# A change to a kernel

A Trainium2 kernel in raw Bass. Each change is traced through the code before it is run; then its result is given, and at the end why.

## The inputs

From the reference program:

~~~python
kernel_name = 'mk_prb_d1_jaxref_r4_77c99b'
_drawn_inputs = setup_inputs
def setup_inputs(seed: int=0):
    np.random.seed(seed)
    _w = jnp.asarray
    def _L0_attn_setup():
        import jax, jax.numpy as jnp
        import numpy as np
        B, N, D = (2, 512, 256)
        H, WS = (16, 128)
        DH = D // H
        HALF = WS // 2
        key = jax.random.key(seed)
        ks = jax.random.split(key, 5)
        return {'x': jax.random.normal(ks[0], (B, N, D), dtype=jnp.float32), 'Wqkv': jax.random.normal(ks[1], (D, 3 * D), dtype=jnp.float32) * 0.02, 'bqkv': jax.random.normal(ks[2], (3 * D,), dtype=jnp.float32) * 0.02, 'Wout': jax.random.normal(ks[3], (D, D), dtype=jnp.float32) * 0.02, 'bout': jax.random.normal(ks[4], (D,), dtype=jnp.float32) * 0.02}
    _L0_attn_in = _L0_attn_setup()
    def _L0_ffn_setup():
        import jax, jax.numpy as jnp
        import numpy as np
        NEG_INF = -1e+30
        def _moe_forward(x, router_w, router_b, w1, b1, w2, b2, top_k=2):
            B, S, D = x.shape
            E = router_w.shape[1]
            logits = jnp.einsum('bsd,de->bse', x, router_w) + router_b
            top_vals, top_idx = jax.lax.top_k(logits, top_k)
            keep = jax.nn.one_hot(top_idx, E, dtype=logits.dtype).sum(-2) > 0
            sparse_logits = jnp.where(keep, logits, NEG_INF)
            gating = jax.nn.softmax(sparse_logits, axis=-1)
            xf = x.reshape(-1, D)
            gf = gating.reshape(-1, E)
            h = jax.nn.relu(jnp.einsum('td,edh->eth', xf, w1) + b1[:, None, :])
            y = jnp.einsum('eth,ehd->etd', h, w2) + b2[:, None, :]
            out = jnp.einsum('etd,te->td', y, gf)
            return out.reshape(B, S, D)
        key = jax.random.key(seed)
        ks = jax.random.split(key, 5)
        B, S, D, E, H = (2, 512, 256, 8, 1024)
        scale = 0.02
        return {'x': jax.random.normal(ks[0], (B, S, D), dtype=jnp.float32), 'router_w': jax.random.normal(ks[1], (D, E), dtype=jnp.float32) * scale, 'router_b': jnp.zeros((E,), dtype=jnp.float32), 'w1': jax.random.normal(ks[2], (E, D, H), dtype=jnp.float32) * scale, 'b1': jnp.zeros((E, H), dtype=jnp.float32), 'w2': jax.random.normal(ks[3], (E, H, D), dtype=jnp.float32) * scale, 'b2': jnp.zeros((E, D), dtype=jnp.float32)}
    _L0_ffn_in = _L0_ffn_setup()
    _d = {'L0_attn_x': _L0_attn_in['x'], 'L0_attn_Wqkv': _L0_attn_in['Wqkv'], 'L0_attn_bqkv': _L0_attn_in['bqkv'], 'L0_attn_Wout': _L0_attn_in['Wout'], 'L0_attn_bout': _L0_attn_in['bout'], 'L0_ffn_router_w': _L0_ffn_in['router_w'], 'L0_ffn_router_b': _L0_ffn_in['router_b'], 'L0_ffn_w1': _L0_ffn_in['w1'], 'L0_ffn_b1': _L0_ffn_in['b1'], 'L0_ffn_w2': _L0_ffn_in['w2'], 'L0_ffn_b2': _L0_ffn_in['b2']}
    _x0 = _d['L0_attn_x']
    _d['L0_attn_x'] = jax.random.normal(jax.random.fold_in(jax.random.key(seed), 1), (8, 512, 256), dtype=_x0.dtype)
    del _x0
    return _d
def setup_inputs(seed=0):
    import zlib
    import numpy as np
    out = dict(_drawn_inputs(seed))
    spreads = {'L0_ffn_router_b': (0.0, 0.303), 'L0_ffn_b1': (0.0, 0.537), 'L0_ffn_b2': (0.0, 0.1)}
    factors = {'L0_attn_Wqkv': 6.085, 'L0_attn_bqkv': 7.665, 'L0_attn_Wout': 5.009, 'L0_attn_bout': 2.933}
    for name, (base, spread) in spreads.items():
        noise = np.random.default_rng([zlib.crc32(name.encode()), seed]).standard_normal(out[name].shape)
        drawn = base * np.exp(spread * noise) if base else spread * noise
        out[name] = jnp.asarray(drawn.astype(out[name].dtype))
    for name, factor in factors.items():
        out[name] = (out[name] * factor).astype(out[name].dtype)
    return out
~~~

## The kernel

This version passes the check below. Parts that the changes do not touch are left out, as marked.

~~~python
import math
from contextlib import ExitStack
import concourse.bass as bass
from concourse import mybir
from concourse.alu_op_type import AluOpType as ALU
F32 = mybir.dt.float32
F32R = mybir.dt.float32r
I32 = mybir.dt.int32
U32 = mybir.dt.uint32
ACT = mybir.ActivationFunctionType
AX = mybir.AxisListType.X
P = 128
B, N, D = 8, 512, 256
T = B * N
H, DH = 16, 16
HALF = 64
E, F = 8, 1024
DC = D // P
FC = F // P
TB = N // P
NT = T // P
HC = P // DH
# ... lines 23 to 34 left out
SENT = -(-2 * NT // (B - 2))
LAST_SENT = 2 * NT - SENT * (B - 3)
# ... lines 37 to 39 left out
ds = bass.ds
# ... lines 41 to 46 left out
START = 1
def start(eng, sems):
    for sem in sems:
        eng.sem_inc(sem, START)
def load_stack(sp, g, b, n):
    q_st, k_st = g.q_heads, g.k_st
    src, c = (b, n * 2 * GP // HC) if n < GROUPS else (b + 1, 0)
    a, ring = n * GP % (HC // 2), n % 2
    for h in range(2):
        for at, q, k in ((0, g.hi_rows, g.hi_rows), (1, g.hi_rows, g.lo_rows), (2, g.lo_rows, g.hi_rows)):
            rows = slice(h * HALF + at * DH, h * HALF + (at + 1) * DH)
            sp.dma_start(q_st[rows, ring, :, h].bitcast(F32),
                         q[ds(src, 1), 0, c, h, :, a:a + GP].rearrange("b r a n -> (b r) a n")
                         ).then_inc(g.s_stack[ring], 16)
            sp.dma_start(k_st[rows, ring].bitcast(F32),
                         k[ds(src, 1), 1, c, h, :, a:a + GP].rearrange("b r a n -> (b r) a n")
                         ).then_inc(g.s_stack[ring], 16)
def norm_project(nc, g):
    with ExitStack() as ctx:
        def sb(name, shape, dt=F32):
            return ctx.enter_context(nc.sbuf_tensor(name, shape, dt))
# ... lines 68 to 71 left out
        ps = ctx.enter_context(nc.psum_tensor("ps_project", [P, 8, 512], F32))
# ... lines 73 to 120 left out
        bank_t, bank_qk, bank_v = (0, 1), (2, 3), 4
        qk_hi = g.pool[:, 0:2 * 2 * DC * N].rearrange("p (r m n) -> p r m n", r=2, m=2 * DC)
        qk_lo = g.pool[:, 2 * 2 * DC * N:4 * 2 * DC * N].rearrange("p (r m n) -> p r m n", r=2, m=2 * DC)
        x_rows = g.x.rearrange("b (t p) d -> b p t d", p=P)
        xn_rows = g.xn_dram.rearrange("(b t p) d -> b p t d", t=TB, p=P)
        QK0 = START + 1
        def more(b, ahead):
            return not isinstance(b, int) or b + ahead < B
        def each_batch(eng, batch):
            with eng.Fori(0, B // 2 - 1) as pair:
                for par in range(2):
                    batch(2 * pair + par, par)
            for par in range(2):
                batch(B - 2 + par, par)
        def v_tiles(n):
            return ps[:, bank_v + 2 * n:bank_v + 2 * n + 2, 0:D].rearrange("p t (c d) -> p t c d", c=DC)
        with nc.Block() as block:
            @block.sync
            def _(sp):
                start(sp, by["sp"])
                start(sp, g.s_stack)
                def load(b, par):
                    sp.dma_start(x[:, par], x_rows[ds(b, 1)].rearrange("b p t d -> (b p) t d")
# ... lines 144 to 151 left out
                def store_xn(b, par):
                    sp.dma_start(xn_rows[ds(b, 1)].rearrange("b p t d -> (b p) t d"),
# ... lines 154 to 158 left out
                def batch(b, par):
                    for half in range(2):
                        m = slice(half * DC, (half + 1) * DC)
                        sp.wait_ge(s_qklo, 4 * b + DC * half + DC + QK0)
                        sp.sem_inc(g.tick, 1)
                        for split, of in ((g.hi_dram, qk_hi), (g.lo_dram, qk_lo)):
                            sp.dma_start(split[ds(b, 1), m].rearrange("b m p n -> (b p) m n"),
                                         of[:, par, m]).then_inc(s_qkstore[par], 16)
                        if half == 0 and more(b, 1):
                            sp.wait_ge(s_xn, b + 2 + START)
                            sp.sem_inc(g.tick, 1)
                            if more(b, 3):
                                sp.wait_ge(s_x, 16 * b + 48 + START)
                                sp.sem_inc(g.tick, 1)
                                load(b + 3, 1 - par)
                            sp.wait_ge(s_xnout, 16 * b + 16 + START)
                            sp.sem_inc(g.tick, 1)
                            store_xn(b + 1, 1 - par)
                with sp.Fori(0, B // 2 - 2) as pair:
                    for par in range(2):
                        batch(2 * pair + par, par)
                for par in range(2):
                    sp.wait_ge(s_qkstore[par], 32 * (B - 4) + START)
# ... lines 182 to 184 left out
                batch(B - 4, 0)
                load_stack(sp, g, 0, 0)
                batch(B - 3, 1)
                load_stack(sp, g, 0, 1)
                batch(B - 2, 0)
                batch(B - 1, 1)
                sp.wait_ge(s_table, 16 + START)
                sp.wait_ge(s_xnout, 16 * B + START)
                for par in range(2):
                    sp.wait_ge(s_qkstore[par], 32 * B + START)
# ... lines 195 to 233 left out
            def _(v):
                start(v, by["v"])
                v.sem_inc(s_qklo, 1)
                def statistics(b, ring):
# ... lines 238 to 242 left out
                    v.sem_inc(g.tick, 1)
# ... lines 244 to 248 left out
                def inverse_root(b, fresh=False):
                    if not fresh:
                        v.wait_ge(s_xn, b + START)
                        v.sem_inc(g.tick, 1)
# ... lines 253 to 265 left out
                def lo_of_tokens(b, ring):
                    for c in range(DC):
                        v.wait_ge(s_hi, 2 * b + c + 1 + START)
                        v.tensor_tensor(xt_lo[:, ring, c], ps[:, bank_t[c], :], xt_hi[:, ring, c].bitcast(F32),
# ... lines 270 to 283 left out
                def batch(b, par):
                    for m in range(2 * DC):
# ... lines 286 to 288 left out
                        v.scalar_tensor_tensor(out=qk_lo[:, par, m].bitcast(F32R), in0=ps[:, bank_qk[m % 2], :],
# ... lines 290 to 300 left out
                    lg_ps = ps[:, bank_v:bank_v + TB, D:D + 2 * E]
# ... lines 302 to 305 left out
                    v.tensor_tensor(g.logits[:, ds(b * TB, TB), :], lg_ps[:, :, 0:E], lg[:], ALU.add
                                    ).then_inc(s_lgout, 1)
                each_batch(v, batch)
                v.wait_ge(s_lgout, B + START)
            @block.scalar
            def _(act):
# ... lines 312 to 315 left out
                def hi_of_tokens(b, ring):
                    for c in range(DC):
                        act.wait_ge(s_tr, 2 * b + c + 1 + START)
                        act.activation(xt_hi[:, ring, c], ps[:, bank_t[c], :], ACT.Copy).then_inc(s_hi, 1)
                def norm(b, ring, fresh=False):
                    act.wait_ge(s_rstd, b + 1 + START)
                    if not fresh:
                        act.wait_ge(s_tr, 2 * b - 2 + START)
                        act.sem_inc(g.tick, 1)
# ... lines 325 to 339 left out
                def batch(b, par):
                    for m in range(2 * DC):
# ... lines 342 to 344 left out
                        if m == 0:
                            act.wait_ge(s_qkstore[par], 32 * (b - par) + START)
                            act.sem_inc(g.tick, 1)
                        act.activation(qk_hi[:, par, m].bitcast(F32R), ps[:, bank_qk[m % 2], :], ACT.Identity,
# ... lines 349 to 359 left out
            def _(pe):
                start(pe, by["pe"])
                pe.wait_ge(s_ident, 2 + START)
                def transpose_tokens(b, ring):
                    pe.wait_ge(s_xn, b + 1 + START)
                    for c in range(DC):
                        for t in range(TB):
                            ins = pe.transpose(ps[:, bank_t[c], t * P:(t + 1) * P],
# ... lines 368 to 371 left out
                def values(b, hi, lo, t):
                    n = 0
                    for c in range(DC):
                        for xx, w, end in ((hi, w_hi, WIDE), (hi, w_lo, 3 * D), (lo, w_hi, WIDE)):
                            ins = pe.matmul(ps[:, bank_v + t, 0:end - 2 * D], xx[:, c, t * P:(t + 1) * P],
                                            w[:, c, 2 * D:end], start=(n == 0), stop=(n == 5),
                                            skip_group_check=True)
# ... lines 379 to 381 left out
                def batch(b, par):
                    hi, lo = xt_hi[:, par], xt_lo[:, par]
                    pe.wait_ge(s_lo, 2 * b + 2 + START)
                    pe.sem_inc(g.tick, 1)
                    for m in range(2 * DC):
                        pe.wait_ge(s_qklo, 4 * b + m - 1 + QK0)
                        n = 0
                        for c in range(DC):
                            for w, xx in ((w_hi, hi), (w_hi, lo), (w_lo, hi)):
                                ins = pe.matmul(ps[:, bank_qk[m % 2], :], w[:, c, m * P:(m + 1) * P],
# ... lines 392 to 394 left out
                        if m == 1:
                            pe.wait_ge(s_vlo, 2 * b + START)
                            pe.sem_inc(g.tick, 1)
# ... lines 398 to 405 left out
def attend(nc, g):
    with ExitStack() as ctx:
        def sb(name, shape, dt=F32):
            return ctx.enter_context(nc.sbuf_tensor(name, shape, dt))
# ... lines 410 to 416 left out
        ps = ctx.enter_context(nc.psum_tensor("ps_attend", [P, 8, 512], F32))
        wo_hi = sb("wo_hi", [P, DC, D], F32R)
        wo_lo = sb("wo_lo", [P, DC, D], F32R)
# ... lines 420 to 435 left out
        part = sb("part", [P, 2, 2, NT])
        expert_f = sb("expert_f", [P, STEPS])
        pick, rest, tied, both = g.pick, g.rest, g.tied, g.both
        in_tile, count, through, earlier, placed, passed = (
            g.in_tile, g.count, g.through, g.earlier, g.placed, g.passed)
# ... lines 441 to 444 left out
        xb = sb("xb", [P, TB, D])
        low = sb("low", [P, WT, TB])
        total = sb("total", [P, DC, TB, HC])
        inv_s = sb("inv_s", [P, TB, HC])
        inv = sb("inv", [P, TB, HC, DH])
        inv_t = sb("inv_t", [P, N])
        pt = sb("pt", [P, 2, 2, SPAN], F32R)
        a_hi = sb("a_hi", [P, DC, N], F32R)
        a_lo = sb("a_lo", [P, DC, N], F32R)
# ... lines 454 to 458 left out
        s_xb = sem("s_xb", "sp")
        s_out = sem("s_out", "sp")
# ... lines 461 to 480 left out
        s_inv = sem("s_inv", "pool")
        s_invs = sem("s_invs", "act")
        s_a = sem("s_a", "v")
        s_ahi = sem("s_ahi", "pool")
        s_alo = sem("s_alo", "pool")
        s_proj = sem("s_proj", "pe")
        s_done = sem("s_done", "v")
        s_biased = sem("s_biased", "pool")
        s_entry = sem("s_entry", "pool")
        s_rows = sem("s_rows", "sp")
        s_sent = ctx.enter_context(nc.semaphore("s_sent"))
        bank_s, bank_t, bank_o, bank_m = ((0, 1), (2, 3)), (4, 5), 6, 7
        heads = DC * HC
        x_rows = g.x.rearrange("b (t p) d -> b p t d", p=P)
        out_rows = g.out.rearrange("b (t p) d -> b p t d", p=P)
        def at_tile(i):
            return slice(W * i, W * i + (P if i == TB - 1 else W))
        def each_batch(eng, batch):
            batch(0, True, False)
            with eng.Fori(1, B - 1) as b:
                batch(b, False, False)
            batch(B - 1, False, True)
        with nc.Block() as block:
            @block.sync
            def _(sp):
                start(sp, by["sp"])
                sp.dma_start(wo_raw, g.Wout.rearrange("(c p) n -> p c n", p=P)).then_inc(s_in, 16)
                sp.dma_start(b_o[:], g.bout.partition_broadcast(P)).then_inc(s_in, 16)
                sp.dma_start(b_v[:], g.bqkv[2 * D:3 * D].rearrange("(c p) -> p c", p=P),
                             allow_slow_non_contiguous=True).then_inc(s_in, 16)
                def next_stack(b, n):
                    sp.wait_ge(s_s, heads * b + 2 * GP * (n - 1) + START)
                    sp.sem_inc(g.tick, 1)
                    load_stack(sp, g, b, n)
                def batch(b, first, last=False):
                    next_stack(b, 2)
                    next_stack(b, 3)
                    if not first:
                        sp.wait_ge(s_done, 2 * b + START)
# ... lines 520 to 532 stand in the diff
                                     ).then_inc(s_rows, 16)
                        for half in range(2):
                            m = slice(half * FC // 2, (half + 1) * FC // 2)
                            sp.wait_ge(s_vm, heads * b + HC * (half + 1) + START)
                            sp.dma_start(g.w2_of(b - 1)[:, m],
                                         g.w2[ds(b - 1, 1)].rearrange("e (m p) d -> (e p) m d", p=P)[:, m]
                                         ).then_inc(s_wload, 16)
# ... lines 540 to 546 stand in the diff
                        next_stack(b, 5)
                batch(0, True)
                with sp.Fori(1, B - 1) as b:
                    batch(b, False)
                batch(B - 1, False, True)
                sp.wait_ge(s_rows, 16 + START)
                sp.wait_ge(s_out, 16 * B + START)
                sp.wait_ge(s_wload, 32 * (E - 1) + 16 + START)
            @block.gpsimd
            def _(pool):
                start(pool, by["pool"])
                def copy_entries(b, sent):
                    tiles = ds((b - 2) * SENT, sent)
                    pool.tensor_copy(entry[:, 0:sent], g.entry[:].rearrange("p t k w -> p (t k) w")[:, tiles, :]
                                     ).then_inc(s_entry, 1)
                    pool.tensor_copy(entry_at[:, 0:sent], g.entry_at[:].rearrange("p t k -> p (t k)")[:, tiles]
                                     ).then_inc(s_entry, 1)
                    pool.wait_ge(s_entry, 2 * b - 2 + START)
                    pool.sem_inc(g.tick, 1)
                def send(at):
                    pool.indirect_dma_start(
                        g.table_dram, bass.IndirectOffsetOnAxis(ap=entry_at[:, at:at + 1], axis=0),
                        entry[:, at, :], None, bounds_check=SLOTS - 1, oob_is_err=False).then_inc(s_sent, 16)
                def repeat_inverse(u):
                    pool.wait_ge(s_rec, u + 1 + START)
                    pool.sem_inc(g.tick, 1)
                    pool.tensor_copy(inv[:], inv_s[:].unsqueeze(3).to_broadcast([P, TB, HC, DH])).then_inc(s_inv, 1)
                def split_output(u, c, fresh):
                    pool.wait_ge(s_a, u + 1 + START)
                    pool.sem_inc(g.tick, 1)
                    if not fresh:
                        pool.wait_ge(s_proj, u - c + START)
                        pool.sem_inc(g.tick, 1)
                    pool.tensor_copy(a_hi[:, c], inv_t[:]).then_inc(s_ahi, 1)
                    pool.wait_ge(s_ahi, u + 1 + START)
                    pool.sem_inc(g.tick, 1)
                    pool.tensor_tensor(a_lo[:, c], inv_t[:], a_hi[:, c].bitcast(F32), ALU.subtract).then_inc(s_alo, 1)
                def batch(b, first, last):
                    second = isinstance(b, int) and b == 1
                    for n in range(heads):
                        m, j, ring = heads * b + n, n % HC, n % 2
                        if not (first and n < 2):
                            pool.wait_ge(s_pv, m - 1 + START)
                            pool.sem_inc(g.tick, 1)
                        old = DH * ((j - 2) % HC)
                        pool.memset(v_m[:, ring, :, :, old:old + DH].rearrange("p h t d -> p (h t) d").bitcast(F32), 0.0)
                        pool.tensor_copy(v_m[:, ring, :, :, DH * j:DH * (j + 1)].rearrange("p h t d -> p (h t) d"),
                                         g.v_chunk(b, n // HC)[:, :, DH * j:DH * (j + 1)]
                                         ).then_inc(s_vm, 1)
                        if j == HC - 1:
                            repeat_inverse(2 * b + n // HC)
                        if j == 1 and not (first and n == 1):
                            split_output(2 * b + n // HC - 1, (n // HC - 1) % DC, first)
                        if second and n == heads - 1:
                            pool.wait_ge(s_placed, 1 + START)
                        if not first and not second:
                            sent = LAST_SENT if last else SENT
                            if n == 2:
                                copy_entries(b, sent)
                            if 2 <= n <= sent // 2 + 1:
                                send(2 * n - 4)
                                send(2 * n - 3)
                            if n == sent // 2 + 2 and sent % 2:
                                send(sent - 1)
# ... lines 611 to 623 stand in the diff
                batch(0, True, False)
                batch(1, False, False)
                with pool.Fori(2, B - 1) as b:
                    batch(b, False, False)
                batch(B - 1, False, True)
                split_output(2 * B - 1, DC - 1, False)
            @block.vector
            def _(v):
                start(v, by["v"])
                def mask(b, k, half, fresh=False):
                    m, ring = heads * b + k, k % WT
                    if half == 0:
                        v.wait_ge(s_s, m + 1 + START)
                        if not fresh:
                            v.wait_ge(s_t, 2 * (m - WT + 1) + START)
                            v.sem_inc(g.tick, 1)
                    for i in (2 * half, 2 * half + 1):
                        cols = at_tile(i)
                        bank = bank_s[k % 2][i // 2]
                        ins = v.tensor_tensor_reduce(
                            out=wt[:, ring, cols], in0=ps[:, bank, cols.start % 512:(cols.stop - 1) % 512 + 1],
                            in1=edge[:] if i == TB - 1 else band[:], scale=1.0, scalar=FAR, op0=ALU.add, op1=ALU.min,
                            accum_out=low[:, ring, i:i + 1])
                        if i % 2:
                            ins.then_inc(s_low, 1)
                def lo_of_weights(b, k, h):
                    m, (hi, lo) = heads * b + k, (pt[:, k % 2, 0], pt[:, k % 2, 1])
                    f, l = h * 512, min(SPAN, h * 512 + 512)
                    v.wait_ge(s_phi, 2 * m + h + 1 + START)
                    v.tensor_tensor(lo[:, f:l], ps[:, bank_t[h], 0:l - f], hi[:, f:l].bitcast(F32),
                                    ALU.subtract).then_inc(s_plo, 1)
                def invert(b, c, fresh):
                    u = 2 * b + c
                    v.wait_ge(s_exp, heads * b + HC * (c + 1) + START)
                    if not fresh:
                        v.wait_ge(s_inv, u + START)
                    v.reciprocal(inv_s[:], total[:, c]).then_inc(s_rec, 1)
                def normalise(u):
                    v.wait_ge(s_pv, HC * (u + 1) + START)
                    v.wait_ge(s_invs, u + 1 + START)
                    v.tensor_tensor(inv_t[:], ps[:, bank_o, :], inv_t[:], ALU.mult).then_inc(s_a, 1)
                def add_projected(b, h, bank=bank_m):
                    v.wait_ge(s_biased, b + 1 + START)
                    v.wait_ge(s_proj, 2 * b + h + 1 + START)
                    v.tensor_tensor(xb[:, 2 * h:2 * h + 2], ps[:, bank, :].rearrange("p (t d) -> p t d", d=D),
                                    xb[:, 2 * h:2 * h + 2], ALU.add).then_inc(s_done, 1)
# ... lines 670 to 672 left out
                def find_top(n, part):
                    left = g.logits if n == 0 else rest
                    if part == 0:
# ... lines 676 to 678 left out
                    elif part == 1:
# ... lines 680 to 694 left out
                def count_tokens():
                    v.wait_ge(s_count, 2 + START)
                    v.tensor_copy(in_tile, ps[:, bank_m, 0:NT * E].rearrange("p (t e) -> p t e", e=E))
                    v.tensor_copy(count, ps[:, bank_m, NT * E:2 * NT * E].rearrange("p (t e) -> p e t", e=E)
# ... lines 699 to 731 left out
                    v.tensor_reduce(slot[:].rearrange("p k t -> p (k t)"), placed.rearrange("p k t e -> p (k t) e"),
                                    AX, ALU.add).then_inc(s_rank, 1)
                def write_entries():
                    v.wait_ge(s_rank, 12 + START)
                    v.tensor_copy(row_i[:], slot[:]).then_inc(s_rank, 1)
                    v.wait_ge(s_rank, 13 + START)
                    v.tensor_scalar(part_i[:, 0], row_i[:], P.bit_length() - 1, None, ALU.arith_shift_right)
                    v.tensor_scalar(part_i[:, 1], row_i[:], P - 1, None, ALU.bitwise_and).then_inc(s_rank, 1)
                    v.wait_ge(s_rank, 14 + START)
                    v.tensor_copy(part[:], part_i[:]).then_inc(s_rank, 1)
                    v.wait_ge(s_rank, 15 + START)
                    v.scalar_tensor_tensor(out=g.entry_at[:].rearrange("p t k -> p k t"), in0=part[:, 1],
                                           scalar=float(HT), in1=part[:, 0], op0=ALU.mult, op1=ALU.add)
                    v.wait_ge(s_ratio, 1 + START)
                    v.tensor_scalar(denom[:], ratio[:], 1.0, None, ALU.add).then_inc(s_rank, 1)
                    v.wait_ge(s_rank, 16 + START)
                    v.reciprocal(gate[:], denom[:]).then_inc(s_rank, 1)
                    v.wait_ge(s_rank, 17 + START)
                    v.tensor_copy(g.entry[:, :, 0, 1], gate[:])
                    v.tensor_tensor(g.entry[:, :, 1, 1], ratio[:], gate[:], ALU.mult)
                    v.tensor_copy(g.entry[:, :, :, 0].bitcast(I32), g.token.unsqueeze(2).to_broadcast([P, NT, 2])
                                  ).then_inc(s_placed, 1)
                def name_steps():
                    v.tensor_tensor(passed, g.step_iota.unsqueeze(2).to_broadcast([P, STEPS, E]),
                                    steps_end[:].unsqueeze(1).to_broadcast([P, STEPS, E]), ALU.is_ge
                                    ).then_inc(s_rank, 1)
                    v.wait_ge(s_rank, 18 + START)
                    v.tensor_reduce(expert_f[:], passed, AX, ALU.add).then_inc(s_rank, 1)
                    v.wait_ge(s_rank, 19 + START)
                    v.tensor_scalar(g.step_expert[:], expert_f[:], float(E - 1), None, ALU.min)
                for k in range(WT - 1):
                    for half in range(2):
                        mask(0, k, half, True)
                def batch(b, first, last):
                    second = isinstance(b, int) and b == 1
                    for n in range(heads):
                        if n % HC == HC - 1:
# ... lines 769 to 776 stand in the diff
                        if first and n == 14:
                            count_tokens()
                        if second and n == 3:
                            place_experts()
                        if second and n == 5:
                            place_tokens()
                        if second and n == 11:
                            write_entries()
                        if second and n == 13:
                            name_steps()
                        for half in range(2):
                            lo_of_weights(b, n, half)
                            if not (last and n + 3 >= heads):
                                mask(b, n + 3, half, first and n == 0)
                        if first and n == 3:
                            v.wait_ge(s_wohi, 1 + START)
                            v.tensor_tensor(wo_lo[:], wo_raw, wo_hi[:].bitcast(F32), ALU.subtract
                                            ).then_inc(s_wolo, 1)
                            v.wait_ge(s_bias, 1 + START)
                            v.tensor_tensor(b_o[:], b_o[:], ps[:, bank_m, 0:D], ALU.add).then_inc(s_bo, 1)
                batch(0, True, False)
                batch(1, False, False)
                with v.Fori(2, B - 1) as b:
                    batch(b, False, False)
                batch(B - 1, False, True)
                normalise(2 * B - 1)
                add_projected(B - 1, 0)
                add_projected(B - 1, 1, bank_t[0])
            @block.scalar
            def _(act):
                start(act, by["act"])
                def exponentials(b, k, half):
                    m, c, j, ring = heads * b + k, k // HC % DC, k % HC, k % WT
                    if j == 0 and half == 0 and k:
                        act.wait_ge(s_rec, 2 * b + k // HC - 1 + START)
                    act.wait_ge(s_low, 2 * m + half + 1 + START)
# ... lines 813 to 818 left out
                def hi_of_weights(b, k, fresh):
                    m = heads * b + k
                    if not fresh:
                        act.wait_ge(s_pv, m - 1 + START)
                    for h in range(2):
                        act.wait_ge(s_t, 2 * m + h + 1 + START)
                        f, l = h * 512, min(SPAN, h * 512 + 512)
                        act.activation(pt[:, k % 2, 0, f:l], ps[:, bank_t[h], 0:l - f], ACT.Copy).then_inc(s_phi, 1)
                def inverse_out(u, fresh):
# ... lines 828 to 830 left out
                    act.activation(inv_t[:, HALF:N], ps[:, bank_m, 0:N - HALF], ACT.Copy)
                    act.activation(inv_t[:, 0:HALF], ps[:, bank_m, N - HALF:N], ACT.Copy).then_inc(s_invs, 1)
# ... lines 833 to 835 left out
                def batch(b, first, last):
                    for n in range(heads):
                        hi_of_weights(b, n, first and n < 2)
                        if not (last and n + 1 >= heads):
                            exponentials(b, n + 1, 1)
                        if n % HC == 0 and not (first and n == 0):
                            inverse_out(2 * b + n // HC - 1, first and n == HC)
                        if first and n == 13:
                            act.wait_ge(s_gap, 1 + START)
                            act.activation(ratio[:], ratio[:], ACT.Exp).then_inc(s_ratio, 1)
                        if first and n == 2:
                            act.wait_ge(s_in, 48 + START)
                            act.activation(wo_hi[:], wo_raw, ACT.Copy).then_inc(s_wohi, 1)
                        if not (last and n + 2 >= heads):
                            exponentials(b, n + 2, 0)
                each_batch(act, batch)
                inverse_out(2 * B - 1, False)
            @block.tensor
            def _(pe):
                start(pe, by["pe"])
                def scores(b, k, fresh=False):
                    m, ring = heads * b + k, k % 2
# ... lines 858 to 865 left out
                    for i in range(TB - 1):
                        pe.matmul(ps[:, bank_s[ring][i // 2], W * (i % 2):W * (i % 2) + W],
                                  q[:, P * (i + 1):P * (i + 2)], kk[:, P * i:P * i + W], start=True, stop=True)
                    out = ps[:, bank_s[ring][1], W:W + P]
                    pe.matmul(out, q[:, N:N + P], kk[:, N - P:N], start=True, stop=False)
                    pe.matmul(out, q[:, 0:P], kk[:, 0:P], start=False, stop=True).then_inc(s_s, 1)
                def transposes(b, k, fresh):
                    m, ring = heads * b + k, k % WT
                    pe.wait_ge(s_exp, m + 1 + START)
                    order = (2 * W + P, 3 * W, 0, P, W, W + P, 2 * W)
                    for n, f in enumerate(order):
                        if n % TB == 0 and not fresh:
                            pe.wait_ge(s_plo, 2 * m + n // TB - 1 + START)
                        ins = pe.transpose(ps[:, bank_t[n // TB], n % TB * P:(n % TB + 1) * P],
                                           wt[:, ring, f:f + P], g.ident[:])
                        if n == TB - 1 or n == len(order) - 1:
                            ins.then_inc(s_t, 1)
                def weighted_values(b, k):
                    m, j, ring = heads * b + k, k % HC, k % 2
                    pe.wait_ge(s_vm, m + 1 + START)
                    pe.wait_ge(s_plo, 2 * m + 2 + START)
                    if j == 0:
                        pe.wait_ge(s_a, 2 * b + k // HC + START)
                    hi, lo = pt[:, ring, 0], pt[:, ring, 1]
                    for t, (a, z, o) in enumerate(((3 * HALF, 3 * P, 0), (3 * P, 5 * P, HALF),
                                                   (5 * P, 7 * P, 3 * HALF), (0, 3 * HALF, 5 * HALF))):
                        for p, (vv, w) in enumerate(((0, hi), (0, lo), (1, hi))):
                            rows = P if j == 0 and p == 0 else max(80, DH * (j + 1))
                            ins = pe.matmul(ps[0:rows, bank_o, o:o + z - a], v_m[:, ring, vv, t, 0:rows], w[:, a:z],
                                            start=(j == 0 and t == 0 and p == 0),
                                            stop=(j == HC - 1 and t == TB - 1 and p == 2),
                                            skip_group_check=True)
                    ins.then_inc(s_pv, 1)
                def transpose_inverse(u):
                    pe.wait_ge(s_inv, u + 1 + START)
                    for i in range(TB):
# ... lines 902 to 921 stand in the diff
                pe.wait_ge(s_in, 48 + START)
                for c in range(DC):
                    ins = pe.matmul(ps[:, bank_m, 0:D], b_v[:, c:c + 1].to_broadcast([P, P]), wo_raw[:, c, :],
                                    start=(c == 0), stop=(c == DC - 1))
                ins.then_inc(s_bias, 1)
                def batch(b, first, last):
                    for n in range(heads):
                        after_first = not (first and n == 0)
                        transposes(b, n, not after_first)
                        if n % HC == 0 and after_first:
                            transpose_inverse(2 * b + n // HC - 1)
                        if not (last and n + 3 >= heads):
# ... lines 934 to 941 stand in the diff
                            pe.wait_ge(s_invs, 1 + START)
                            pe.matmul(ps[:, bank_m, 0:NT * E], g.before, sel, start=True, stop=True).then_inc(s_count, 1)
                            pe.matmul(ps[:, bank_m, NT * E:2 * NT * E], g.ones, sel, start=True, stop=True,
                                      skip_group_check=True).then_inc(s_count, 1)
                each_batch(pe, batch)
# ... lines 947 to 953 stand in the diff
            return ctx.enter_context(nc.sbuf_tensor(name, shape, dt))
        by = {"sp": [], "pool": [], "v": [], "act": [], "pe": []}
        def sem(name, engine):
            by[engine].append(ctx.enter_context(nc.semaphore(name)))
            return by[engine][-1]
        def dma_sem(name):
            return ctx.enter_context(nc.semaphore(name))
        ps = ctx.enter_context(nc.psum_tensor("ps_experts", [P, 8, 512], F32))
        w1_hi = sb("w1_hi", [P, DC, F], F32R)
        w1_lo = sb("w1_lo", [P, DC, F], F32R)
        w2_hi = sb("w2_hi", [P, FC, D], F32R)
        w2_lo = sb("w2_lo", [P, FC, D], F32R)
        b1 = sb("b1_s", [P, E * FC])
        b2 = sb("b2_s", [P, E, D])
        index = sb("index", [P, RING, 2], U32)
        target = sb("target", [P, 2], U32)
        xg = sb("xg", [P, RING, 2, D])
        xt_hi = sb("xgt_hi", [P, DC, ROWS], F32R)
        xt_lo = sb("xgt_lo", [P, DC, ROWS], F32R)
        hid = sb("hid", [P, 2, 2, ROWS])
        h_hi = sb("h_hi", [P, FC, ROWS], F32R)
        h_lo = sb("h_lo", [P, FC, ROWS], F32R)
        gated_b2 = sb("gated_b2", [P, 2, D])
        y = sb("y", [P, 2, D])
        s_b1 = sem("s_b1", "sp")
        s_b2 = sem("s_b2", "sp")
        s_last = sem("s_last", "sp")
        s_landed = sem("s_landed", "sp")
        s_xz = sem("s_xz", "v")
        s_idx = sem("s_idx", "pool")
        s_g = [dma_sem("s_g0"), dma_sem("s_g1")]
        s_tr = sem("s_tr4", "pe")
        s_xhi = sem("s_xhi", "act")
        s_xlo = sem("s_xlo", "v")
        s_w1hi = sem("s_w1hi", "act")
        s_w1lo = sem("s_w1lo", "v")
# ... lines 990 to 1001 left out
        bank_h, bank_t, bank_y = (0, 1, 2, 3), 4, (5, 6)
        FG, MG = F // 2, FC // 2
        out_tokens = g.out.rearrange("b n d -> (b n) d")
        def expert_of(eng, s):
            return eng.value_load(g.step_expert[0:1, ds(s, 1)], min_val=0, max_val=E - 1)
        with nc.Block() as block:
            @block.sync
            def _(sp):
# ... lines 1010 to 1017 left out
                sp.sem_inc(s_landed, 2)
            @block.gpsimd
            def _(pool):
                start(pool, by["pool"])
                def gather(s, row_step, ring):
                    pool.tensor_copy(index[:, ring], g.rows[:, ds(2 * row_step, 2), 0].bitcast(U32)).then_inc(s_idx, 1)
                    pool.wait_ge(s_idx, s + 1 + START)
                    pool.sem_inc(g.tick, 1)
# ... lines 1026 to 1035 left out
                with pool.Fori(0, STEPS // RING) as trip:
                    for turn in range(RING):
                        s = RING * trip + turn
                        pool.tensor_copy(target[:], g.rows[:, ds(2 * s, 2), 0].bitcast(U32)).then_inc(s_target, 1)
                        pool.wait_ge(s_target, s + 1 + START)
                        pool.sem_inc(g.tick, 1)
                        pool.wait_ge(s_y, s + 1 + START)
                        pool.sem_inc(g.tick, 1)
# ... lines 1044 to 1048 left out
                        for h in range(2):
                            pool.wait_ge(s_g[h], 16 * s + 48)
                            pool.sem_inc(g.tick, 1)
                        pool.wait_ge(s_tr, s + 1 + START)
                        pool.sem_inc(g.tick, 1)
                        gather(s + 3, (s + 3) % STEPS, turn)
                        for h in range(2):
                            pool.wait_ge(s_sum[h], 16 * s + 16)
                            pool.sem_inc(s_summed if h else g.tick, 1)
# ... lines 1058 to 1060 left out
            def _(v):
# ... lines 1062 to 1072 left out
                def lo_of_rows(s):
                    v.wait_ge(s_xhi, s + 1 + START)
                    v.tensor_tensor(xt_lo[:].rearrange("p c n -> p (c n)"), ps[:, bank_t, :],
# ... lines 1076 to 1085 left out
                first = expert_of(v, 0)
                lo_of_w1(0, first, 0)
                lo_of_rows(0)
                lo_of_w1(0, first, 1)
                lo_of_w2(0, first, 0)
                with v.Fori(0, STEPS // RING) as trip:
                    for turn in range(RING):
# ... lines 1093 to 1100 left out
                        v.sem_inc(g.tick, 1)
# ... lines 1102 to 1108 left out
                        v.sem_inc(g.tick, 1)
                        for h in range(2):
                            ins = v.scalar_tensor_tensor(
                                out=y[:, h], in0=ps[:, bank_y[h], 0:D], scalar=g.rows[:, ds(2 * s + h, 1), 1],
# ... lines 1113 to 1115 left out
            def _(act):
# ... lines 1117 to 1123 left out
                def hi_of_rows(s):
                    act.wait_ge(s_tr, s + 1 + START)
                    act.sem_inc(g.tick, 1)
                    act.activation(xt_hi[:].rearrange("p c n -> p (c n)"), ps[:, bank_t, :], ACT.Copy
                                   ).then_inc(s_xhi, 1)
                def hidden(s, e, n):
                    act.wait_ge(s_l1, 4 * s + n + 1 + START)
                    act.sem_inc(g.tick, 1)
                    act.wait_ge(s_h, (4 * s + n - 1 if n > 1 else 4 * s) + START)
                    act.sem_inc(g.tick, 1)
                    for j in range(2):
                        ins = act.activation(hid[:, n % 2, j], ps[:, bank_h[n], j * ROWS:(j + 1) * ROWS],
                                             ACT.Relu, bias=b1[:, ds(e * FC + 2 * n + j, 1)])
                    ins.then_inc(s_hid, 1)
                def gated_bias(s, e):
                    act.wait_ge(s_b2, 16 + START)
                    act.wait_ge(s_y, s + START)
                    act.sem_inc(g.tick, 1)
                    for h in range(2):
                        ins = act.activation(gated_b2[:, h], b2[:, ds(e, 1), :], ACT.Copy,
                                             scale=g.rows[:, ds(2 * s + h, 1), 1])
                    ins.then_inc(s_gated, 1)
                first = expert_of(act, 0)
                hi_of_w1(first, 0)
                hi_of_rows(0)
                hi_of_w1(first, 1)
                hi_of_w2(first, 0)
                act.wait_ge(s_b1, 16 + START)
                with act.Fori(0, STEPS // RING) as trip:
                    for turn in range(RING):
# ... lines 1154 to 1161 left out
                        act.sem_inc(g.tick, 1)
# ... lines 1163 to 1167 left out
                        act.sem_inc(g.tick, 1)
                        hi_of_w2(e_next, 0)
            @block.tensor
            def _(pe):
                start(pe, by["pe"])
                def transpose_rows(s, ring):
# ... lines 1174 to 1176 left out
                    for c in range(DC):
                        for h in range(2):
                            ins = pe.transpose(ps[:, bank_t, (c * 2 + h) * P:(c * 2 + h + 1) * P],
# ... lines 1180 to 1182 left out
                with pe.Fori(0, STEPS // RING) as trip:
                    for turn in range(RING):
# ... lines 1185 to 1187 left out
                        for m in range(FC):
# ... lines 1189 to 1191 left out
                            for c in range(DC):
                                for w, xx in ((w1_hi, xt_hi), (w1_hi, xt_lo), (w1_lo, xt_hi)):
                                    ins = pe.matmul(ps[:, bank_h[m // 2], m % 2 * ROWS:(m % 2 + 1) * ROWS],
# ... lines 1195 to 1201 left out
                        for m in range(FC):
# ... lines 1203 to 1206 left out
                            for h in range(2):
                                for k, (a, w) in enumerate(((h_hi, w2_hi), (h_lo, w2_hi), (h_hi, w2_lo))):
                                    ins = pe.matmul(ps[:, bank_y[h], 0:D], a[:, m, h * P:(h + 1) * P], w[:, m, :],
# ... lines 1210 to 1212 left out
def build(nc, g):
    with ExitStack() as ctx:
        def sb(name, shape, dt=F32):
            return ctx.enter_context(nc.sbuf_tensor(name, shape, dt))
        g.xn_dram = nc.dram_tensor("xn_rows", (T, D), F32).ap()
        g.hi_dram = nc.dram_tensor("qk_hi", (B, 2 * DC, P, N), F32).ap()
        g.lo_dram = nc.dram_tensor("qk_lo", (B, 2 * DC, P, N), F32).ap()
# ... lines 1220 to 1224 left out
        start = g.spare - B * per_batch
# ... lines 1226 to 1229 left out
        def carve(*shape, dt=F32):
            nonlocal at
            size = math.prod(shape)
            flat = g.pool[:, at:at + size] if dt is F32 else g.pool[:, at:at + size].bitcast(dt)
# ... lines 1234 to 1240 left out
        g.late, g.ones, g.before = carve(P), carve(P), carve(P)
# ... lines 1242 to 1245 left out
        g.rest, g.tied, g.both = g.placed[:, 0], g.placed[:, 1], carve(NT, E)
        g.in_tile, g.earlier = carve(NT, E), carve(NT, E)
        g.count, g.through = carve(E, NT), carve(E, NT)
# ... lines 1249 to 1254 left out
        def v_chunk(b, c):
            return g.pool[:, ds(b * per_batch + start + c * per_chunk, per_chunk)].rearrange("p (h d) -> p h d", d=P)
        def v_of(b, split, t):
            return g.pool[:, ds(b * per_batch + start, per_batch)].rearrange(
                "p (c s t d) -> p s t c d", c=DC, s=2, t=TB)[:, split, t:t + 2]
        def w1_of(e):
            return g.pool[:, ds(e * per_expert, DC * F)].rearrange("p (c f) -> p c f", c=DC)
        def w2_of(e):
            return g.pool[:, ds(e * per_expert + DC * F, FC * D)].rearrange("p (m d) -> p m d", m=FC)
        g.v_of, g.v_chunk, g.w1_of, g.w2_of = v_of, v_chunk, w1_of, w2_of
        g.tick = ctx.enter_context(nc.semaphore("tick"))
# ... lines 1266 to 1284 left out
def kernel(**inputs):
# ... lines 1286 to 1292 left out
    g.out = nc.dram_tensor("out", (B, N, D), F32, kind="ExternalOutput").ap()
# ... lines 1294 to 1296 left out
~~~

## The check

Each version is built for the chip and then run in the instruction-level simulator with its race detector on. The run must end, and the outputs must be finite and agree with the reference within bounds. A version can fail by a data race, a semaphore race, a deadlock, NaN or inf, wrong values, a read of memory that it has not written, or a refusal by the build. The simulator fills memory that was never written with NaN and refuses most reads of bytes that still belong to an earlier tile. The race detector takes semaphore waits and drains, with what follows from them, as order. Queue order serves between TensorE's matmuls and transposes, except in the row-tile case below; on another engine it does not order a compute instruction's write after an earlier compute instruction's read, whatever the distance. It also counts as data races, when nothing orders them, two engines on one PSUM bank and 32-partition quadrant, reads included; two matmuls from different row tiles of one tiling mode into one bank and quadrant; and two Pool instructions in which different Q7 cores both read or both write the same 16 partitions, the cores being counted from each operand's start partition. A wait on an engine's compute instruction covers its earlier compute instructions. Most reads of SBUF or PSUM bytes last written under another tensor's name are refused, padding included.

## Change 1, to the kernel above

~~~diff
--- before.py
+++ after.py
@@ -520,13 +520,17 @@
                         sp.sem_inc(g.tick, 1)
                         sp.dma_start(out_rows[ds(b - 1, 1)].rearrange("b p t d -> (b p) t d"), xb[:]
                                      ).then_inc(s_out, 16)
+                    if not last:
+                        next_stack(b, 4)
+                    if not first:
+                        sp.wait_ge(s_out, 16 * b + START)
+                        sp.sem_inc(g.tick, 1)
+                    sp.dma_start(xb[:], x_rows[ds(b, 1)].rearrange("b p t d -> (b p) t d")).then_inc(s_xb, 16)
+                    if not first:
                         sp.wait_ge(s_wload, 32 * b - 32 + START)
                         sp.sem_inc(g.tick, 1)
                         sp.dma_start(g.w1_of(b - 1), g.w1[ds(b - 1, 1)].rearrange("e (c p) f -> (e p) c f", p=P)
                                      ).then_inc(s_wload, 16)
-                        sp.wait_ge(s_out, 16 * b + START)
-                        sp.sem_inc(g.tick, 1)
-                    sp.dma_start(xb[:], x_rows[ds(b, 1)].rearrange("b p t d -> (b p) t d")).then_inc(s_xb, 16)
                     if last:
                         sp.wait_ge(s_sent, 16 * 2 * NT)
                         sp.dma_start(g.rows[:], g.table_dram.rearrange("(p h) w -> p h w", p=P)
@@ -540,7 +544,6 @@
                         sp.wait_ge(s_done, 2 * b + 2 + START)
                         sp.dma_start(out_rows[ds(b, 1)].rearrange("b p t d -> (b p) t d"), xb[:]).then_inc(s_out, 16)
                     else:
-                        next_stack(b, 4)
                         if not first:
                             sp.dma_start(g.w2_of(b - 1), g.w2[ds(b - 1, 1)].rearrange("e (m p) d -> (e p) m d", p=P)
                                          ).then_inc(s_wload, 16)
@@ -611,13 +614,12 @@
                             if n == heads - 2 and not last:
                                 pool.wait_ge(s_sent, 16 * SENT * (b - 1))
                                 pool.sem_inc(g.tick, 1)
-                        if n == heads - TB:
+                        if n == heads - 3:
                             if first:
                                 pool.wait_ge(s_bo, 1 + START)
                             pool.wait_ge(s_xb, 16 * b + 16 + START)
                             pool.sem_inc(g.tick, 1)
-                        if n >= heads - TB:
-                            t = n - heads + TB
+                        for t in {heads - 3: (0,), heads - 2: (1, 2), heads - 1: (3,)}.get(n, ()):
                             ins = pool.tensor_tensor(xb[:, t], xb[:, t], b_o[:], ALU.add)
                         if n == heads - 1:
                             ins.then_inc(s_biased, 1)
@@ -769,8 +771,8 @@
                             invert(b, n // HC, first and n == HC - 1)
                         if n % HC == 1 and not (first and n == 1):
                             normalise(2 * b + n // HC - 1)
-                        if n in (4, 6) and not first:
-                            add_projected(b - 1, (n - 4) // 2)
+                        if n in (5, 8) and not first:
+                            add_projected(b - 1, (n - 5) // 3)
                         if first and n in (3, 4, 5, 6, 11, 12):
                             k = (3, 4, 5, 6, 11, 12).index(n)
                             find_top(k // 3, k % 3)
@@ -902,20 +904,21 @@
                         ins = pe.transpose(ps[:, bank_m, i * P:(i + 1) * P],
                                            inv[:, i].rearrange("p h d -> p (h d)"), g.ident[:])
                     ins.then_inc(s_invt, 1)
-                def project(b, h, bank=bank_m):
+                def project(b, h, part=None, bank=bank_m):
                     pe.wait_ge(s_wolo, 1 + START)
                     pe.wait_ge(s_alo, 2 * b + 2 + START)
                     if bank == bank_m:
                         pe.wait_ge(s_done, 2 * b + h + START)
-                    for t in range(2):
-                        k = 0
-                        tok = (2 * h + t) * P
-                        for c in range(DC):
-                            for a, w in ((a_hi, wo_hi), (a_lo, wo_hi), (a_hi, wo_lo)):
-                                ins = pe.matmul(ps[:, bank, t * D:(t + 1) * D], a[:, c, tok:tok + P],
-                                                w[:, c, :], start=(k == 0), stop=(k == 5))
-                                k += 1
-                    ins.then_inc(s_proj, 1)
+                    products = [(t, c, a, w) for t in range(2) for c in range(DC)
+                                for a, w in ((a_hi, wo_hi), (a_lo, wo_hi), (a_hi, wo_lo))]
+                    third = len(products) // 3
+                    for k, (t, c, a, w) in enumerate(products):
+                        if part is None or k // third == part:
+                            tok = (2 * h + t) * P
+                            ins = pe.matmul(ps[:, bank, t * D:(t + 1) * D], a[:, c, tok:tok + P], w[:, c, :],
+                                            start=(k % 6 == 0), stop=(k % 6 == 5), skip_group_check=True)
+                    if part in (None, 2):
+                        ins.then_inc(s_proj, 1)
                 scores(0, 0, True)
                 scores(0, 1, True)
                 scores(0, 2)
@@ -934,8 +937,8 @@
                             scores(b, n + 3)
                         if after_first:
                             weighted_values(b, n - 1)
-                        if n in (3, 5) and not first:
-                            project(b - 1, (n - 3) // 2)
+                        if 2 <= n <= 7 and not first:
+                            project(b - 1, (n - 2) // 3, (n - 2) % 3)
                         if first and n == 13:
                             sel = both.rearrange("p t e -> p (t e)")
                             pe.wait_ge(s_pick, 1 + START)
@@ -947,7 +950,7 @@
                 transpose_inverse(2 * B - 1)
                 weighted_values(B - 1, heads - 1)
                 project(B - 1, 0)
-                project(B - 1, 1, bank_t[0])
+                project(B - 1, 1, bank=bank_t[0])
 def experts(nc, g):
     with ExitStack() as ctx:
         def sb(name, shape, dt=F32):
~~~

### Trace

1. Hunks, in order.
   - sync: `next_stack(b, 4)` and the `xb` load move ahead of the w1 load, whose `s_wload` wait moves with it; the old `next_stack(b, 4)` goes.
   - gpsimd: the bias adds on `xb` run at n = 13 (t 0), 14 (t 1, 2) and 15 (t 3); the `s_xb` wait moves to n = 13.
   - vector: `add_projected(b - 1, h)`, which reads `bank_m`, moves from n = 4, 6 to n = 5, 8.
   - tensor: `project` gains `part`; its 12 matmuls into `bank_m` are cut in three.
   - tensor: `project` is called at n = 2..7 instead of 3 and 5.
   - tensor: the tail call passes `bank=` by keyword.

2. Constants: `HC = P // DH` = 8, `DC` = 2, `heads` = 16, and `bank_m` = 7. Bank 7 has three uses in a middle batch: `transpose_inverse` writes it at n = 0 and 8, ACT's `inverse_out` reads it, and `project` and `add_projected` write and read it.

3. Sync hunk. Does a moved load lose a wait? The `xb` load keeps `sp.wait_ge(s_out, 16 * b + START)`, so the previous store has finished reading `xb`. The w1 load keeps `s_wload` ≥ 32b - 32 and is merely issued later. `load_stack` for n = 4 still goes through the `s_s` wait in `next_stack`, and at `last` it is still skipped. Could the earlier `next_stack(b, 4)` stall Pool's `s_xb` wait for ever? `GP` is in a part left out. The stack wait depends on scores that PE issues; the old order also awaited them before n = 5. The Pool wait at n = 13 blocks `s_vm` only for head 14 on (head 13's copy precedes it in the loop body), so PE can go on through `weighted_values(b, 13)`. No cycle shows in the printed lines.

4. Pool hunk. {13: (0,), 14: (1, 2), 15: (3,)} covers t = 0..3 once. At n = 15 `ins` is the t = 3 add and carries `s_biased`. In batch 0, `s_bo` is awaited at n = 13; VectorE raises it at n = 3. Closed.

5. `project` by parts. `products` has 2 * 2 * 3 = 12 entries and `third` = 4. Part 0 has k 0..3, part 1 has k 4..7, part 2 has k 8..11. `start` falls at k = 0 and 6, `stop` at 5 and 11. Does the second `start`, which clears the bank's has_written bits, harm t = 0? Its six products are finished by then, and the clear leaves data alone, as the PSUM page of the Trainium skill says. Other matmuls between parts go to other banks: scores 0..3, transposes 4 and 5, values 6. `ins.then_inc(s_proj, 1)` fires once per h, at part 2.

6. Operands `a_hi`, `a_lo` over the longer span. `split_output(2b, 0)` runs at Pool n = 9 with `pool.wait_ge(s_proj, u - c + START)`, value 2b + START, which needs both halves of `project(b - 1)`. It cannot overwrite early.

7. `project` against earlier readers of bank 7. At n = 2 for b = 1 it waits `s_alo` ≥ 2 + START, which follows `split_output(1)`, `normalise(1)` and `s_invs` ≥ 2, so ACT's reads at n = 0 are over. At n = 5 (h = 1) it waits `s_done` ≥ 1 + START, given by VectorE's n = 5 add, which needs `s_proj` from PE n = 4. PE's n = 5 does not precede that add, so there is no deadlock here.

8. Next use of bank 7 after `project(b - 1, 1)`: PE n = 8 runs `transposes(b, 8)`, then `transpose_inverse(2b + 1 - 1)`, which writes all 512 columns of bank 7. VectorE's `add_projected(b - 1, 1)` reading bank 7 is now at VectorE n = 8. Is that read ordered before the transposes? `transpose_inverse` is printed whole: its only wait is `pe.wait_ge(s_inv, u + 1 + START)`, with no `s_done`.

9. The chain behind that wait, for b = 1, u = 2: `s_inv` ≥ 3 + START comes from Pool's `repeat_inverse(2)` at n = 7, which waits `s_rec` ≥ 3 + START, raised by VectorE's `invert(1, 0)` at n = 7. Before the change the adds stood at n = 4 and 6, ahead of that `invert`, and a wait on an engine's compute instruction covers its earlier compute instructions, so the chain covered the read. Now the second add follows `invert`, and the chain says nothing about it.

10. Could another wait close it? After the last `project` part at PE n = 7, PE runs `transposes(1, 8)`. With m = 24 it waits `s_exp` ≥ 25 + START and `s_plo` ≥ 47 and 48 + START. The `s_plo` values come from `lo_of_weights(1, 7, 0)` and `(1, 7, 1)`, in VectorE n = 7, before the add. `s_exp` for head 8 needs `s_low` of `mask(1, 8)`, issued in VectorE n = 5, also before the add. Later VectorE work, `lo_of_weights(1, 8)`, needs `s_t` from these transposes; `mask(1, 11)` needs `scores(1, 11)`, which PE issues after `transpose_inverse`.

11. Could left-out lines close it? The wait lines inside `scores` come before this `project` part on PE (n = 7) or after `transpose_inverse` (n = 8). At n = 7 a wait for the add would block, since the add needs `s_proj` from a later PE instruction. Nothing between the last part and the inverse transposes is left out on PE. The omitted lines in ACT's `exponentials` could matter only by awaiting `s_done` for an add that has just been moved; the printed lines show no such link.

12. The result: VectorE's `ps[:, bank_m, :]` read and PE's inverse transposes into bank 7, all four quadrants, are unordered. The add itself waits for `s_proj`, so it starts only near the time PE moves on to n = 8. ACT's `inverse_out(2b)` reads the same bank at n = 8, after `s_invt` by its name, so a second unordered pair with VectorE follows. This recurs for b = 1 to 7.

13. Remaining places. The tail keeps `project(B - 1, 0)`, then h = 1 into `bank_t[0]` with `part=None`, so `s_proj` rises at each. The n = 0 inverse at the next batch follows `invert(b, 1)` at VectorE n = 15, after the n = 8 add: ordered.

14. Weighing. The unordered pair on bank 7 in batch 1 exists on every schedule. Overwritten projections could also give wrong numbers, but the race detector should meet the pair first. Forecast: a data race, by PSUM bank conflict, between `add_projected(b - 1, 1)` and `transpose_inverse(2b)`.

Verdict before the run: it fails with a data race (chance of passing: 4 in 100).

### Result

The version failed with a data race.

~~~text
PsumBankConflict: PSUM bank conflict (core 0): PE WRITE(ps_attend) and the earlier DVE READ(ps_attend) both use PSUM bank 7, partitions 0-31, and nothing orders them: the earlier instruction is DVE instruction #511 and engine PE is only synchronized with DVE instructions through #506.
Prior Instruction I-2505 : DVE TensorTensor wait:S[s_proj]>=3 out=[dt.float32@xb_set+512:[[1024, 128], [1, 512]]] in=[dt.float32@ps_attend_set+3584:[[4096, 128], [1, 512]], dt.float32@xb_set+512:[[1024, 128], [1, 512]]] op=AluOpType.add  update:S[s_done]++1
Current Instruction I-4855 :  PE Matmult wait:S[s_inv]>=R[PE_tmp_4704] out=[dt.float32@ps_attend_set+3584:[[4096, 128], [1, 128]]] in=[dt.float32@ident_set:[[128, 128], [1, 128]], dt.float32@inv_set:[[512, 128], [1, 128]]] start_tensor_calc=True stop_tensor_calc=True is_transpose=True tile_size=(128, 128) tile_position=(0, 0) 
~~~

## Trying a fix

Steps 8 and 9 found this. The PE write I-4855 is the inverse transpose that waits only on `s_inv`; the bank 7 read I-2505 is DVE #511, an `add_projected` read, while PE is synchronized only through #506. PE must await `s_done` before those transposes at n = 8.

~~~diff
--- before.py
+++ after.py
@@ -933,4 +933,6 @@
                         transposes(b, n, not after_first)
                         if n % HC == 0 and after_first:
+                            if n == HC and not first:
+                                pe.wait_ge(s_done, 2 * b + START)
                             transpose_inverse(2 * b + n // HC - 1)
                         if not (last and n + 3 >= heads):
~~~

`s_done` reaches 2b + START with the second add of batch b - 1, so PE, and ACT behind `s_invt`, follow that read. The add needs `s_proj` from PE n = 7 and stands before `lo_of_weights(b, 8, 0)`, so no cycle arises. The next `s_done` increment needs later projections, so it is ordered after this wait. The remaining risk is a second fault in the moved Sync loads or in left-out lines; a pass is likely. Chance of passing: 90 in 100.

The patched version passed the check.

The pass confirms that the added wait orders the bank 7 read before the inverse transposes, with no deadlock; the patched version was not run on a chip. It cures the fault and keeps every hunk. It gives up only PE's freedom to start those transposes before the second add ends. That add could instead stand ahead of `invert` at vector n = 7, a placement that was not run and whose freedom from deadlock rests on the left-out waits of `scores`. That ACT follows through `s_invt` rests on left-out lines.

## Why change 1 failed

The deciding rule is in the check and on the PSUM page of the Trainium skill: PE writing and VectorE reading one bank and quadrant must be ordered. Before the change, both adds stood ahead of the `invert` whose count reaches `s_inv`, so that wait covered them. The page says the hardware neither arbitrates nor stalls, raises `PSUM_COLLISION`, and returns wrong data, so a chip is open to harm whenever the accesses overlap.

The trace in hindsight. Steps 8 to 10 decided it: the sole wait in `transpose_inverse`, the chain back to `invert(1, 0)`, and the `s_plo` counts 47 and 48, which come from head 7. The result settles step 11's doubt about the left-out lines of `exponentials`: no unseen wait orders the add. Step 12's second pair, ACT's `inverse_out` read against the same add, rests on a left-out wait, taken as `s_invt` by name; the failing run did not reach it. If that guess holds, the patched version does not have it, since the inverse transposes there follow both adds.

To carry over. When a PSUM access is moved later on its engine, check each later access by another engine to that bank and quadrant, reads included: a wait on an instruction of the moved access's engine that used to cover the access may now stop short of it.
